# A change to a kernel

A Trainium2 kernel in raw Bass. Each change is traced through the code before it is run; then its result is given, and at the end why.

## The inputs

From the reference program:

~~~python
kernel_name = 'mk_seq_preln_d1_jaxref_r4_d938a2'
_drawn_inputs = setup_inputs
def setup_inputs(seed: int=0):
    np.random.seed(seed)
    _w = jnp.asarray
    def _L0_attn_setup():
        import jax, jax.numpy as jnp
        import numpy as np
        H = 1024
        D = H // 4
        key = jax.random.key(seed)
        k1, k2, k3, k4, k5 = jax.random.split(key, 5)
        x = jax.random.normal(k1, (4, 1024, H), dtype=jnp.float32)
        s_in = 1.0 / np.sqrt(H)
        Wqkv = jax.random.normal(k2, (H, 3 * D), dtype=jnp.float32) * s_in
        bqkv = jax.random.normal(k3, (3 * D,), dtype=jnp.float32) * 0.01
        Wo = jax.random.normal(k4, (D, H), dtype=jnp.float32) * (1.0 / np.sqrt(D))
        bo = jax.random.normal(k5, (H,), dtype=jnp.float32) * 0.01
        return {'x': x, 'Wqkv': Wqkv, 'bqkv': bqkv, 'Wo': Wo, 'bo': bo}
    _L0_attn_in = _L0_attn_setup()
    def _L0_ffn_setup():
        import jax, jax.numpy as jnp
        import numpy as np
        HID, INT, LAT, NE, K = (1024, 2048, 512, 8, 2)
        LN_EPS = 1e-05
        def _layernorm(x, gamma, beta):
            mu = jnp.mean(x, axis=-1, keepdims=True)
            var = jnp.var(x, axis=-1, keepdims=True)
            return (x - mu) * jax.lax.rsqrt(var + LN_EPS) * gamma + beta
        key = jax.random.key(seed)
        ks = jax.random.split(key, 8)
        s = lambda d: 1.0 / np.sqrt(d)
        return {'hidden_states': jax.random.normal(ks[0], (4, 512, HID), jnp.float32), 'gate_w': jax.random.normal(ks[1], (HID, NE), jnp.float32) * s(HID), 'up_w': jax.random.normal(ks[2], (HID, INT), jnp.float32) * s(HID), 'down_w': jax.random.normal(ks[3], (INT, HID), jnp.float32) * s(INT), 'fc1_w': jax.random.normal(ks[4], (HID, LAT), jnp.float32) * s(HID), 'fc2_w': jax.random.normal(ks[5], (LAT, HID), jnp.float32) * s(LAT), 'expert_w': jax.random.normal(ks[6], (LAT, LAT), jnp.float32), 'ln_gamma': jnp.ones((HID,), jnp.float32), 'ln_beta': jnp.zeros((HID,), jnp.float32)}
    _L0_ffn_in = _L0_ffn_setup()
    _d = {'L0_attn_x': _L0_attn_in['x'], 'L0_attn_Wqkv': _L0_attn_in['Wqkv'], 'L0_attn_bqkv': _L0_attn_in['bqkv'], 'L0_attn_Wo': _L0_attn_in['Wo'], 'L0_attn_bo': _L0_attn_in['bo'], 'L0_ffn_gate_w': _L0_ffn_in['gate_w'], 'L0_ffn_up_w': _L0_ffn_in['up_w'], 'L0_ffn_down_w': _L0_ffn_in['down_w'], 'L0_ffn_fc1_w': _L0_ffn_in['fc1_w'], 'L0_ffn_fc2_w': _L0_ffn_in['fc2_w'], 'L0_ffn_expert_w': _L0_ffn_in['expert_w'], 'L0_ffn_ln_gamma': _L0_ffn_in['ln_gamma'], 'L0_ffn_ln_beta': _L0_ffn_in['ln_beta']}
    _x0 = _d['L0_attn_x']
    _d['L0_attn_x'] = jax.random.normal(jax.random.fold_in(jax.random.key(seed), 1), (2, 2048, 1024), dtype=_x0.dtype)
    del _x0
    return _d
def setup_inputs(seed=0):
    import zlib
    import numpy as np
    out = dict(_drawn_inputs(seed))
    spreads = {'L0_ffn_ln_gamma': (1.0, 0.2), 'L0_ffn_ln_beta': (0.0, 0.1)}
    factors = {'L0_attn_bqkv': 4.043, 'L0_attn_bo': 5.323}
    for name, (base, spread) in spreads.items():
        noise = np.random.default_rng([zlib.crc32(name.encode()), seed]).standard_normal(out[name].shape)
        drawn = base * np.exp(spread * noise) if base else spread * noise
        out[name] = jnp.asarray(drawn.astype(out[name].dtype))
    for name, factor in factors.items():
        out[name] = (out[name] * factor).astype(out[name].dtype)
    return out
~~~

## The kernel

This version passes the check below. Parts that the changes do not touch are left out, as marked.

~~~python
from contextlib import ExitStack
import concourse.bass as bass
from concourse import mybir
ALU = mybir.AluOpType
ACT = mybir.ActivationFunctionType
AX = mybir.AxisListType
F32 = mybir.dt.float32
F32R = mybir.dt.float32r
I32 = mybir.dt.int32
H = 1024
S = 2048
NB = 2
# ... lines 13 to 23 left out
    def __init__(self, sem, keys, by=1, parts=1):
        self.sem, self.by, self.parts, self.n = sem, by, parts, 0
# ... lines 26 to 31 left out
    def up(self, key):
        assert self.keys[self.n // self.parts] == key, (key, self.keys[self.n // self.parts])
        self.n += 1
        return self.sem, self.by
# ... lines 36 to 38 left out
    def up(self):
        self.n += 1
        return self.sem, 1
# ... lines 42 to 45 left out
        self.eng, self.met = eng, {}
    def wait_ge(self, sem, value):
        if self.met.get(id(sem), 0) < value:
            self.met[id(sem)] = value
            self.eng.wait_ge(sem, value)
# ... lines 51 to 77 left out
def layer(nc, x, wqkv, bqkv, wo, bo, gate, upw, down0, down1, expt, fc2, gamma, beta, quad_c,
          x1d, x2d, qd, kd, vd, e2d, ups, downs, out):
    ctx = ExitStack()
    with ctx:
        def sem(name):
            return ctx.enter_context(nc.semaphore(name))
        def ev(name, keys, by=1, parts=1):
            return Event(sem(name), keys, by, parts)
        def dma(name, keys, parts=1):
            return Event(sem(name), keys, 16, parts)
# ... lines 88 to 144 left out
        pturn = sb("pturn", [128, 2048], 180)
# ... lines 146 to 155 left out
        xq = {(a, u): sb(f"xq{a}{u}", [128, 4, 512], 16 * u + 8 * a) for a in range(2) for u in range(2)}
        def xbuf(name, kb):
            return [sb(name + p, [128, 4, 512], kb + d, F32R) for p, d in (("h", 0), ("l", 8))]
        xopA, xopB, xopC = xbuf("xopA", 112), xbuf("xopB", 192), xbuf("xopC", 164)
        xop_first = {(0, 1): xbuf("xop01", 16), (0, 2): xbuf("xop02", 64)}
        xop_next = {1: xbuf("xop1", 92), 2: xbuf("xop2", 72)}
        hq = {"11": sb("hq11", [128, 10, 512], 92), "12": sb("hq12", [128, 10, 512], 32),
              "21": sb("hq21", [128, 10, 512], 52), "22": sb("hq22", [128, 10, 512], 72)}
        def pair(name, kb):
            return [sb(name + p, [128, 512], kb + d, F32R) for p, d in (("h", 0), ("l", 2))]
        hring = [pair(f"hr{i}", 192 + 4 * i) for i in range(3)]
        wring = [pair(f"wr{i}", kb) for i, kb in enumerate((180, 184, 128))]
        spare = [0, 4, 8, 12, 16, 20, 24, 76, 52, 56, 28, 112, 116, 120, 124, 84, 72, 60, 64, 68]
        wlast = [pair(f"wz{i}", spare[i]) for i in range(10)]
        hlast = [pair(f"hz{i}", spare[10 + i]) for i in range(10)]
        stageF = [sb(f"stf{i}", [128, 512], 208 + 2 * i) for i in range(3)]
        gam = sb("gam", [128, 1024], 132)
        bet = sb("bet", [128, 1024], 160)
        oq = {n: sb(n, [128, 4, 512], kb) for n, kb in (("o11", 136), ("oe", 144), ("o21", 152), ("ox", 172))}
        xia, xib = sb("xia", [128, 16, 256], 112), sb("xib", [128, 16, 256], 136)
        xr = [sb("xr0", [128, 1024], 164), sb("xr1", [128, 1024], 168)]
        xrl = {4: xr[0], 5: xr[1], 6: sb("xr6", [128, 1024], 188), 7: sb("xr7", [128, 1024], 108)}
        xrl.update({t: sb(f"xrz{t}", [128, 1024], 92 + 4 * t) for t in range(4)})
        sbc = sb("sbc", [128, 2, 512], 188)
        sx = sb("sx", [128, 16, 32], 214)
        xf = x.rearrange("b s h -> (b s) h")
        of = out.rearrange("b s h -> (b s) h")
        STG = [("et", 0), ("f2", 0, 0), ("f2", 0, 1), ("et", 1), ("f2", 1, 0), ("f2", 1, 1), ("et", 2),
               ("f2", 2, 0), ("f2", 2, 1), ("f2", 3), ("et", 3), ("w", 1, 0), ("w", 2, 0), ("w", 1, 1),
               ("w", 2, 1), ("w", 0, 0), ("w", 0, 1)]
        STG_DVE = [("et", 0), ("f2", 0, 0), ("f2", 0, 1), ("f2", 1, 1), ("f2", 2, 1), ("et", 3)]
        SLAB_DVE = [(0, 0), (0, 1), (0, 2)] + [(c, 0) for c in range(1, 8)]
        SLABS = [(c, j) for c in range(8) for j in range(8)]
# ... lines 189 to 194 stand in the diff
        for i, s in enumerate((41, 43, 45, 47, 49, 51, 53, 58, 59, 60)):
            TURN.setdefault(LAST - 60 + s, []).append(LAST + i)
        WSEQ = [0, 1, 2] + [k for K in sorted(TURN) for k in TURN[K]]
        WAT = {K: i for i, K in enumerate(WSEQ)}
        W_DVE = [K for K in WSEQ if K >= LAST and K % 2]
        XKEYS = [(n, p, j) for n in range(NBK) for p in UP for j in range(4)]
        X_POOL = [k for k in XKEYS if k[0] == 0 and k[1] != 4]
        HOPS = [hop_order(n) for n in range(NBK)]
        HOPKEYS = [(n, i) for n in range(NBK) for _, i in HOPS[n]]
        H_POOL = [(n, i) for n in range(NBK - 1) for s, i in HOPS[n] if 36 <= s < 60 and s % 2 == 0]
        H_SUMS = {}
        for n in range(NBK):
            fin = n == NBK - 1
            for s in range(70):
                H_SUMS[n, s] = [(name, c) for c in range(10) for name, at in
                                (("S2", 3 + 6 * c // 5), ("S4", 14 + c if fin else 14 + 11 * c // 10),
                                 ("S3", 19 + c if fin else 24 + 13 * c // 10)) if at == s]
        def acts(n):
            own = [(n, "11", c) for c in range(10)] if n == 0 else []
            return own + [(n, "22" if c < 6 else "21", c) for c in range(10)]
        def fins(n):
            own = [(n, "11", c) for c in range(10)] if n else []
            return own + [(n, "21" if c < 6 else "22", c) for c in range(10)] + [(n, "12", c) for c in range(10)]
        e2_bank = {(lt, hh): 2 * lt + hh if lt < 3 else 7 - hh for lt in range(4) for hh in range(2)}
        p_e2 = ev("p_e2", [k for k in e2_bank])
        p_stat = ev("p_stat", [(c, x) for c in range(8) for x in "ab"])
        p_qk = ev("p_qk", [(c, ct) for c in range(8) for ct in range(4)])
        p_v = ev("p_v", [k for c in range(8) for k in [(c, t, 7) for t in range(3)] + [(c, 3, j) for j in range(8)]])
        p_bob = ev("p_bob", [0])
        p_s = ev("p_s", [(g, kb) for g in GS for kb in QUARTERS])
        p_pv = ev("p_pv", [(C, d) for C in PAIRS for d in range(2)])
        p_wo = ev("p_wo", [(C, u) for C in PAIRS for u in QUARTERS])
        p_up = ev("p_up", [(n, s) for n in range(NBK) for s in range(70)])
# ... lines 228 to 239 left out
        a_exp = ev("a_exp", [(g, kb) for g in GS for kb in QUARTERS])
        a_pt = ev("a_pt", [(g, u) for g in GS for u in QUARTERS])
# ... lines 242 to 265 left out
        v_mx = ev("v_mx", [(g, kb) for g in GS for kb in QUARTERS])
        v_nm = ev("v_nm", GS)
        v_tp = ev("v_tp", [(g, kb) for g in GS for kb in QUARTERS])
        v_sum = ev("v_sum", GS)
        v_rinv = ev("v_rinv", GS)
# ... lines 271 to 295 left out
        v_mean = ev("v_mean", range(NBK))
        v_rs3 = ev("v_rs3", list(range(NBK)) + ["t01", "t23"])
        v_fin = ev("v_fin", [(n, t) for n in range(NBK - 1) for t in range(8)] + [(NBK - 1, 4), (NBK - 1, 5)])
        v_last = ev("v_last", [("add", 0), ("add", 1), ("mean", 1), ("add", 2), ("mean", 2), (0, 0), (0, 1), (1, 0),
                               ("add", 3), ("mean", 3), (2, 0), (3, 0), (3, 1)])
        g_chain = Chain(sem("g_chain"))
        g_stg = ev("g_stg", [k for k in STG if k not in STG_DVE])
        g_norm = ev("g_norm", [0])
        g_slab = ev("g_slab", [k for k in SLABS if k not in SLAB_DVE])
        g_prep = ev("g_prep", [(i, k) for i in range(40) if i % 3 != 2 for k in range(3)])
        g_wo = ev("g_wo", [0])
        g_xadd = ev("g_xadd", GS, 1, 2)
        g_pt = ev("g_pt", [(g, u) for g in GS for u in QUARTERS if (g, u) not in PT_DVE])
        g_x2 = ev("g_x2", GS)
        g_w = ev("g_w", [K for K in WSEQ if K not in W_DVE])
        g_x = ev("g_x", X_POOL)
        g_xs = ev("g_xs", [(0, "T1", i) for i in range(2)])
        g_hs = ev("g_hs", [(n, *k) for n in range(NBK - 1) for s in range(70) for k in H_SUMS[n, s]])
        g_hop = ev("g_hop", H_POOL)
        g_xb = ev("g_xb", [(n, t) for n in range(NBK - 1) for t in range(8)]
                  + [(NBK - 1, t) for t in (4, 5, 6, 7, 0, 1, 2, 3)])
        g_mid = ev("g_mid", [(6, 0), (6, 1), (7, 0), (7, 1), (0, 1), (1, 0), (1, 1), (2, 0), (2, 1), (3, 1)])
        g_fin = ev("g_fin", [(6, 0), (6, 1), (7, 0), (7, 1), (1, 1), (2, 1)])
        d_cst = dma("d_cst", [0], 2)
        d_xh = dma("d_xh", [0], 4)
        d_xi = [dma(f"d_xi{i}", [c for c in range(8) if c % 2 == i], 4) for i in range(2)]
        d_st = [dma(f"d_st{i}", STG[i::5]) for i in range(5)]
        d_e2 = dma("d_e2", range(4), 2)
        d_pb = [dma(f"d_pb{b}", [k for i in range(b, 40, 5) for k in ([(i, 0), (i, 1)] if i >= 20 else [(i, 1)])])
                for b in range(5)]
        d_ps = [dma(f"d_ps{b}", range(b, 40, 5)) for b in range(5)]
        d_ksp = dma("d_ksp", range(4), 2)
        d_vsp = dma("d_vsp", range(4), 2)
        d_qsp = dma("d_qsp", range(8), 2)
# ... lines 330 to 336 stand in the diff
        d_x1 = [dma(f"d_x1{i}", range(i, 32, 2)) for i in range(2)]
        d_x2 = [dma(f"d_x2{i}", range(i, 32, 2)) for i in range(2)]
        d_in = [dma(f"d_in{u}", [(0, 3)] * (u == 0) + [(n, k) for n in range(1 - u, NBK) for k in range(4)], 4)
                for u in range(2)]
        d_sf = [dma(f"d_sf{i}", WSEQ[i::3]) for i in range(3)]
        d_gate = dma("d_gate", [0])
        d_gb = dma("d_gb", [0, 1])
        d_xr = [dma(f"d_xr{t}", range(NBK)) for t in range(8)]
        d_out = [dma(f"d_out{t}", list(range(NBK - 1)) + [(NBK - 1, hh) for hh in range(2 if t < 4 else 1)])
                 for t in range(8)]
        def stg_lo(k):
            return v_stg[k] if k in v_stg else g_stg[k]
        def slab_lo(c, j):
            return v_slab[c, j] if (c, j) in v_slab else g_slab[c, j]
        def prep_done(i, k=2):
            return v_prep[i, k] if i % 3 == 2 else g_prep[i, k]
        def pt_lo(g, u):
            return v_pt[g, u] if (g, u) in v_pt else g_pt[g, u]
        def w_lo(K):
            return v_w[K] if K in v_w else g_w[K]
        def x_lo(n, p, j):
            return v_x[n, p, j] if (n, p, j) in v_x else g_x[n, p, j]
        def hop_lo(n, i):
            return v_hop[n, i] if (n, i) in v_hop else g_hop[n, i]
        def hop_at(n, p, c):
            return hop_lo(n, 10 * DOWN[n].index(p) + c)
        def h_sum(n, name, c):
            return v_hs[n, name, c] if (n, name, c) in v_hs else g_hs[n, name, c]
        def h_fin(n, q, c):
            return v_hf[n, q, c] if (n, q, c) in v_hf else a_act[n, q, c]
        def x_sum(n, name, j):
            return v_xs[n, name, j // 2] if (n, name, j // 2) in v_xs else g_xs[n, name, j // 2]
        def x_from(n, p, j):
            if p in (1, 2, 3):
                return v_t2[n, int(p == 3), j if p == 1 else 4 + j]
            return x_sum(n, {6: "T2", 7: "T3", 5: "T1", 4: "T4"}[p], j)
        def h_from(n, p, c):
            if p in (1, 2, 4):
                return h_fin(n, {1: "11", 2: "12", 4: "22"}[p], c)
            return h_sum(n, {6: "S2", 3: "S4", 7: "S3", 5: "S1"}[p], c)
        def pe_slot(K):
            n, k = divmod(K, PER)
            return p_up[n, k] if k < 70 else p_dn[n, k - 70, 3]
        def up_freed(n, s):
            p, c = UP[s // 10], s % 10
            return a_e[n, c] if p == 1 else v_up[n, p, c]
        def s_freed(g, kb):
            return v_stt[(g - 3) // 2, kb] if g in (15, 31) and kb >= 2 else a_exp[g, kb]
        def tok(g):
            return 2048 * ORDER[g // 16] + 128 * (g % 16)
        def rows(n, u):
            return 2048 * ORDER[n // 2] + 1024 * (n % 2) + 512 * u
        def land(g):
# ... lines 390 to 395 stand in the diff
            if C in (6, 14):
                return (4, 5, 2, 3)[u]
            return ((4, 5, 7, 6) if C == 15 else (6, 4, 5, 7))[u]
        def x2_of(n, u):
            return (XI[0], xib)[u] if n == 0 else xia
        x_at = {1: (0, 0), 2: (1, 0), 6: (0, 0), 3: (1, 1), 7: (0, 1), 5: (0, 0), 4: (1, 0)}
        x_sums = {"T3": ((0, 1), (1, 1), (0, 1), ALU.subtract), "T2": ((0, 0), (0, 1), (0, 0), ALU.add),
                  "T4": ((1, 0), (0, 0), (1, 0), ALU.subtract), "T1": ((0, 0), (1, 1), (0, 0), ALU.subtract)}
        h_of = {1: "11", 2: "12", 6: "11", 3: "12", 7: "11", 4: "22", 5: "21"}
        h_sums = {"S1": ("21", "21", "22", ALU.add), "S2": ("11", "21", "11", ALU.subtract),
                  "S4": ("12", "12", "11", ALU.subtract), "S3": ("11", "22", "11", ALU.subtract)}
        def xop_of(n, p):
            if p in (1, 2):
                return xop_next[p] if n else xop_first[n, p]
            return xopA if p in (6, 7, 4) else xopB if n else xopC
        def w_of(K):
            return wlast[K - LAST] if K >= LAST else wring[K % 3]
        def hslot(n, i):
            return hlast[i - 60] if n == NBK - 1 and i >= 60 else hring[(70 * n + i) % 3]
        def o_of(n, t, hh):
            if hh == 0:
                return oq["o11" if t < 4 else "o21"][:, t % 4, :]
            return oq["oe" if (t < 4) == (n == NBK - 1) else "ox"][:, t % 4, :]
        def up_bank(n, s):
            return ((4, 5, 6, 0, 1, 2, 3) if n else range(7))[s % 7]
        def stg_parts(k):
            t = stageA[STG.index(k) % 5]
            if k[0] == "et":
                return eth[:, k[1], :], etl[:, k[1], :], t[:, 0:512]
            if k[0] == "f2":
                a, b = (0, 1024) if len(k) == 2 else (512 * k[2], 512 * k[2] + 512)
                return f2h[:, k[1], a:b], f2l[:, k[1], a:b], t[:, 0:b - a]
            part, half = k[1:]
            cols = slice(256 * part, 256 * part + 256)
            return (wh[:, 4 * half:4 * half + 4, cols], wl[:, 4 * half:4 * half + 4, cols],
                    t[:, :].rearrange("p (a b) -> p a b", a=4))
        def slab_parts(j):
            return xh[:, j, :], xl[:, j, :], XT[j % 4][:, :]
        def qk_parts(c, ct):
            d = ct % 2
            if ct >= 2:
                return kT[0][:, c % 4, d, :], kT[1][:, c % 4, d, :], ps[:, ct, :]
            return qst[:, :, 0, d, :], qst[:, :, 1, d, :], ps[:, ct, :].rearrange("p (c t) -> p c t", c=2)
        def v_bank(c, t):
            return (4, 5, 7)[t % 3 if c < 7 else t % 2]
        def v_parts(c, t):
            k = 4 * (c % 4) + t
            return (vv[0][:, :, k, :], vv[1][:, :, k, :],
                    ps[:, v_bank(c, t), 0:256].rearrange("p (d c) -> p d c", d=2))
        def pt_parts(g, u):
            src = land(g)[:, :].rearrange("p (i s b) -> p s i b", i=4, b=32)[:, 4 * u:4 * u + 4]
# ... lines 447 to 452 stand in the diff
            hi, lo = w_of(K)
            return hi[:, :], lo[:, :], stageF[WAT[K] % 3][:, :]
        def x_parts(n, p, j):
            hi, lo = xop_of(n, p)
            return hi[:, j, :], lo[:, j, :], xq[x_at[p]][:, j, :]
        def hop_parts(n, i):
            hi, lo = hslot(n, i)
            return hi[:, :], lo[:, :], hq[h_of[DOWN[n][i // 10]]][:, i % 10, :]
        block = ctx.enter_context(nc.Block())
        @block.sync
        def _(eng):
            w = Waits(eng)
            def load_cut(dst, done, key, src, g0=0, g1=16):
                for i in range(4):
                    eng.dma_start(dst[32 * i:32 * i + 32, g0:g1, :],
                                  src[32 * g0:32 * g1, 256 * i:256 * i + 256].rearrange("(g b) h -> b g h", b=32)
                                  ).then_inc(*done.up(key))
            def load_stage(k):
                i = STG.index(k)
                if i >= 5:
                    w.wait_ge(*stg_lo(STG[i - 5]))
                src = {"et": lambda a: expt[a // 2, :, 512 * (a % 2):512 * (a % 2) + 512],
                       "f2": lambda a, h=None: fc2[a] if h is None else fc2[a, :, 512 * h:512 * h + 512],
                       "w": lambda part, half: wqkv[2 * part + half]}[k[0]](*k[1:])
                eng.dma_start(stageA[i % 5][:, 0:src.shape[-1]], src).then_inc(*d_st[i % 5].up(k))
            def prep_load(i):
                b, (c, half) = i % 5, divmod(i, 2)
                cols = slice(256 * half, 256 * half + 256)
                for k in (("w", 1, 1), ("w", 2, 1), ("w", 0, 0), ("w", 0, 1)):
                    w.wait_ge(*stg_lo(k))
                if i >= 5:
                    w.wait_ge(*d_ps[b][i - 5])
                if c < 10:
                    eng.dma_start(pb[b][:, :, :], upw[c][:, :, cols]).then_inc(*d_pb[b].up((i, 1)))
                    return
                c -= 10
                eng.dma_start(pb[b][:, 0:2, :], down0[c][:, :, cols]).then_inc(*d_pb[b].up((i, 0)))
                if c >= 6:
                    w.wait_ge(*d_e2[3])
                eng.dma_start(pb[b][:, 2:4, :], (down1[c] if c < 6 else e2d[c - 6])[:, :, cols]
                              ).then_inc(*d_pb[b].up((i, 1)))
            def prep_store(i):
                b, (c, half) = i % 5, divmod(i, 2)
                w.wait_ge(*prep_done(i))
                eng.dma_start((ups[c] if c < 10 else downs[c - 10])[:, :, 256 * half:256 * half + 256],
                              pb[b][:, :, :]).then_inc(*d_ps[b].up(i))
            def prep(c, slot):
                for n in PREP[c, slot]:
                    i, k = divmod(n, 3)
                    if n == 0:
                        for first in range(3):
                            prep_load(first)
                    if k == 0 and i:
                        prep_store(i - 1)
                    if k == 1 and i + 3 < 40:
                        prep_load(i + 3)
                    if n == 119:
                        prep_store(39)
            def qload(C):
                qc = 8 * ORDER[C // 8] + C % 8
                w.wait_ge(*d_qsp[qc // 2])
                eng.dma_start(qs[C % 2][:, :, :, :].rearrange("p l d c -> p (l d c)").bitcast(F32),
                              qd[qc].rearrange("p l d c -> p (l d c)")).then_inc(*d_q[C % 2].up(C))
            def shuffle(g):
                for h in (g - 1, g - 2):
                    if h >= 0 and land(h) is land(g):
                        w.wait_ge(*pt_lo(h, 2))
                        w.wait_ge(*pt_lo(h, 3))
                if g == 0:
# ... lines 522 to 534 stand in the diff
                    if C == 0:
                        w.wait_ge(*d_qsp[7])
                        w.wait_ge(*slab_lo(7, 7))
                        w.wait_ge(*slab_lo(7, 6))
                    else:
                        w.wait_ge(*v_stt[C - 1, 2 * i + 1])
                    eng.dma_start(xt[i][:, :], xf[tok(g):tok(g) + 128, :]).then_inc(*d_x[i].up(g))
            def store1(C):
                for i in range(2):
                    g = 2 * C + i
                    w.wait_ge(*v_stt[C, 2 * i + 1])
                    eng.dma_start(x1d[tok(g):tok(g) + 128, :], x1t[i][:, :]).then_inc(*d_x1[i].up(g))
            def store2(C, i):
                g = 2 * C + i
                w.wait_ge(*g_x2[g])
                eng.dma_start(cut(C, x2d[tok(g):tok(g) + 128, :]), x2n[C][i]).then_inc(*d_x2[i].up(g))
            def load_k(kb):
                w.wait_ge(*p_s[15, kb])
                for p in range(2):
                    eng.dma_start(kT[p][:, kb, :, :].rearrange("p d c -> p (d c)").bitcast(F32),
                                  kd[p, kb]).then_inc(*d_kl[kb].up(0))
            def load_v(d):
                w.wait_ge(*p_pv[7, d])
                for p in range(2):
                    eng.dma_start(vv[p][:, d, :, :].rearrange("p k c -> p (k c)").bitcast(F32),
                                  vd[p, d].rearrange("p k c -> p (k c)")).then_inc(*d_vl[d].up(0))
            for k in STG[:3]:
                load_stage(k)
            load_cut(XI[0], d_xh, 0, xf, 0, 8)
            for k in STG[3:6]:
                load_stage(k)
            load_cut(XI[0], d_xi[0], 0, xf, 8, 16)
            eng.dma_start(quad[:, :], quad_c).then_inc(*d_cst.up(0))
            eng.dma_start(bias[:, :], bqkv).then_inc(*d_cst.up(0))
# ... lines 569 to 572 left out
            for c in range(8):
# ... lines 574 to 600 left out
                for t in range(4):
                    prep(c, 8 + t)
                    if c == 7 and t <= 1:
                        shuffle(t)
# ... lines 605 to 609 left out
            def fetch(i):
# ... lines 611 to 625 left out
                w.wait_ge(*pt_lo(30, 3))
# ... lines 627 to 637 left out
            for g in range(2, 34):
# ... lines 639 to 645 left out
                if g == 18:
                    shuffle(17)
# ... lines 648 to 650 left out
                if i == 0:
# ... lines 652 to 657 left out
                    if g < 32 and g != 16:
                        shuffle(g)
# ... lines 660 to 662 left out
                    if g == 30:
                        w.wait_ge(*pt_lo(29, 3))
                        load_x2(0, 0, 0, 4)
                    if g == 16:
                        load_v(0)
                        shuffle(16)
# ... lines 669 to 673 left out
                else:
                    if g < 32 and g != 17:
                        shuffle(g)
# ... lines 677 to 701 left out
            for n in range(NBK):
                fin = n == NBK - 1
                for s in range(70):
                    turnover(PER * n + s)
                    if n == 0:
                        if s in (0, 2, 4, 6):
                            for u in range(4):
                                w.wait_ge(*v_stt[15, u])
                            w.wait_ge(*pt_lo(31, 2))
                            w.wait_ge(*pt_lo(31, 3))
# ... lines 712 to 716 left out
                        if s == 12:
                            w.wait_ge(*v_tp[31, 3])
# ... lines 719 to 777 left out
            w.wait_ge(*d_e2[3])
            w.wait_ge(*d_qsp[7])
        @block.scalar
        def _(eng):
            w = Waits(eng)
            def stage_hi(k):
                hi, _, src = stg_parts(k)
                w.wait_ge(*d_st[STG.index(k) % 5][k])
                eng.copy(hi, src).then_inc(*a_stg.up(k))
            def e2_evac(lt):
                for hh in range(2):
                    w.wait_ge(*p_e2[lt, hh])
                    eng.copy(e2s[lt][:, 512 * hh:512 * hh + 512], ps[:, e2_bank[lt, hh], :]).then_inc(*a_e2.up((lt, hh)))
            def e2_store(lt):
                for hh in range(2):
                    w.wait_ge(*a_e2[lt, hh])
                for hh in range(2):
                    eng.dma_start(e2d[lt, :, hh, :], e2s[lt][:, 512 * hh:512 * hh + 512]).then_inc(*d_e2.up(lt))
            def slab_hi(c, j):
                hi, _, src = slab_parts(j)
                w.wait_ge(*v_turn[c, j])
                if c:
                    w.wait_ge(*p_v[c - 1, 3, j])
                eng.copy(hi, src).then_inc(*a_slab.up((c, j)))
            def exps(g):
                w.wait_ge(*v_nm[g])
                if g:
                    w.wait_ge(*v_tp[g - 1, 3])
                    w.wait_ge(*v_sum[g - 1])
                for i in range(35, 40):
                    w.wait_ge(*d_ps[i % 5][i])
                for kb in range(4):
                    eng.activation(prob[:, 512 * kb:512 * kb + 512], ps[:, kb, :], ACT.Exp, bias=nm[:, 0:1],
                                   scale=1.0 / 16, accum_out=rs[:, kb:kb + 1]).then_inc(*a_exp.up((g, kb)))
# ... lines 812 to 818 stand in the diff
                    if g == 31:
                        w.wait_ge(*d_x2[0][26])
                        w.wait_ge(*d_x2[1][27])
                    eng.copy(hi, src).then_inc(*a_pt.up((g, u)))
            def at_hi(C, d):
                hi, _, src = at_parts(d)
                w.wait_ge(*p_pv[C, d])
                if C:
                    w.wait_ge(*p_wo[C - 1, 3])
                w.wait_ge(*d_qsp[7])
                eng.copy(hi, src).then_inc(*a_at.up((C, d)))
            def w_hi(K):
                hi, _, src = w_parts(K)
# ... lines 832 to 838 stand in the diff
                    w.wait_ge(*p_up[NBK - 1, 69])
                else:
                    w.wait_ge(*hop_at(NBK - 1, 5, 9))
                eng.copy(hi, src).then_inc(*a_w.up(K))
            def x_hi(n, p, j):
                hi, _, src = x_parts(n, p, j)
                w.wait_ge(*x_from(n, p, j))
                eng.copy(hi, src).then_inc(*a_x.up((n, p, j)))
            def hop_hi(n, i):
                hi, _, src = hop_parts(n, i)
                p, c = DOWN[n][i // 10], i % 10
                w.wait_ge(*h_from(n, p, c))
                if n == NBK - 1 and i >= 67:
                    w.wait_ge(*hop_at(n, 5, 9))
                elif n == NBK - 1 and i >= 60:
                    w.wait_ge(*p_up[n, 69])
                    w.wait_ge(*hop_at(n, 4, 9))
                    w.wait_ge(*h_sum(n, "S3", 9))
                elif i >= 3:
                    w.wait_ge(*p_dn[n, i - 3, 3])
                elif n:
                    w.wait_ge(*p_up[n, 59])
                else:
                    w.wait_ge(*v_t2[0, 0, 7])
                eng.copy(hi, src).then_inc(*a_hop.up((n, i)))
            def turnover(K):
                for k in TURN.get(K, ()):
                    w_hi(k)
            def squared(n, s):
                if s == 0:
                    return
                p, c = UP[(s - 1) // 10], (s - 1) % 10
                if p == 2 and n == 0:
                    q, ready = "11", v_up[n, 2, c]
                elif p == 5 and c < 6:
                    q, ready = "22", v_up[n, 5, c]
                elif p == 5:
                    q, ready = "21", v_up[n, 5, c, "21"]
# ... lines 877 to 879 left out
                w.wait_ge(*ready)
# ... lines 881 to 889 left out
            for c in range(8):
                for j in range(8):
                    if j == 0:
                        slab_hi(c, 2)
                    if j + 3 < 8:
                        slab_hi(c, j + 3)
                    if c == 0 and j == 0:
                        for lt in range(2, 4):
                            e2_evac(lt)
                        for lt in range(2):
                            e2_store(lt)
                    if c == 0 and j == 2:
                        for lt in range(2, 4):
                            e2_store(lt)
                    if c == 0 and j in (3, 4):
                        stage_hi(("w", 0, j - 3))
                for ct in (2, 3, 0, 1):
                    hi, _, src = qk_parts(c, ct)
                    if ct >= 2 and c >= 4:
                        w.wait_ge(*d_ksp[c - 4])
                    if ct >= 2 and c == 0:
                        w.wait_ge(*d_e2[3])
                    if ct < 2 and c:
                        w.wait_ge(*d_qsp[c - 1])
                    w.wait_ge(*p_qk[c, ct])
                    eng.activation(hi, src, ACT.Identity, bias=bias[:, ct:ct + 1], scale=1.0).then_inc(*a_qk.up((c, ct)))
                for t in range(4):
                    if c < 7 and t == 3:
                        for j in range(2):
                            slab_hi(c + 1, j)
                    hi, _, src = v_parts(c, t)
                    w.wait_ge(*p_v[c, t, 7])
                    if c >= 4:
                        w.wait_ge(*d_vsp[c - 4])
                    if c == 0:
                        w.wait_ge(*d_e2[3])
# ... lines 926 to 931 stand in the diff
                if g == 17:
                    at_hi(pc, 1)
                if g == 2:
                    pt_hi(1)
                    exps(2)
                    w.wait_ge(*d_wo[0])
                    w.wait_ge(*p_v[7, 3, 7])
                    eng.copy(woh[:, :, :], wos[:, :, :]).then_inc(*a_wo.up(0))
                elif g < 32 and g not in (16, 18):
                    exps(g)
                    if g == 31:
                        at_hi(pc, 0)
                    if g % 2 and g != 17:
# ... lines 945 to 950 stand in the diff
                    if g == 18:
                        pt_hi(17)
                        exps(18)
                    if g == 32:
                        w.wait_ge(*p_s[31, 3])
                        for j in range(4):
                            x_hi(0, 1, j)
                    if g != 30:
                        at_hi(pc, 0)
                    if g == 32:
                        w_hi(0)
                    if g == 16:
                        exps(16)
                else:
                    if g == 33:
                        at_hi(pc, 1)
                        w_hi(1)
# ... lines 968 to 973 stand in the diff
                    turnover(PER * n + s)
                    squared(n, s)
                    if s < 10:
                        w.wait_ge(*p_up[n, s])
                        eng.copy(hq["12"][:, s, :], ps[:, up_bank(n, s), :]).then_inc(*a_e.up((n, s)))
                    if n == 0:
                        if 5 <= s < 9:
                            w.wait_ge(*p_pv[14, 1])
                            x_hi(0, 2, s - 5)
                        if 14 <= s < 18:
                            x_hi(0, 6, s - 14)
                    elif 10 <= s < 14:
                        w.wait_ge(*v_t2[n, 1, 7])
                        x_hi(n, 6, s - 10)
                    if s in (19, 21, 23, 25):
                        if n:
                            w.wait_ge(*p_dn[n - 1, 69, 3])
                        else:
                            for i in range(2):
                                w.wait_ge(*d_x2[i][30 + i])
                                w.wait_ge(*d_x1[i][30 + i])
                                w.wait_ge(*g_x2[30 + i])
                        x_hi(n, 3, (s - 19) // 2)
                    if 31 <= s < 35:
                        w.wait_ge(*p_up[n, 29])
                        x_hi(n, 7, s - 31)
                    if 40 <= s < 44:
                        w.wait_ge(*p_up[n, 39])
                        x_hi(n, 5, s - 40)
                    if 50 <= s < 54:
                        w.wait_ge(*p_up[n, 49])
                        x_hi(n, 4, s - 50)
                    if s >= 67:
# ... lines 1007 to 1067 left out
        def _(eng):
# ... lines 1069 to 1072 left out
            def low(parts, ready, done):
                hi, lo, src = parts
                w.wait_ge(*ready)
# ... lines 1076 to 1142 left out
                    i, k = divmod(n, 3)
                    if i % 3 != 2:
                        continue
                    a = [pb[i % 5][:, x, :] for x in range(4)]
                    if k == 0:
                        w.wait_ge(*d_pb[i % 5][i, 1])
                        if i < 20:
                            last = chain(eng.tensor_tensor(a[0], a[0], a[2], ALU.subtract))
                            w.wait_ge(*last)
                            eng.tensor_tensor(a[2], a[2], a[3], ALU.add).then_inc(*v_prep.up((i, 0)))
                        else:
                            last = chain(eng.tensor_tensor(a[0], a[1], a[0], ALU.subtract))
                            w.wait_ge(*last)
                            eng.tensor_tensor(a[1], a[3], a[1], ALU.subtract).then_inc(*v_prep.up((i, 0)))
                    elif k == 1:
                        w.wait_ge(*v_prep[i, 0])
                        eng.tensor_tensor(a[3], a[3], a[0], ALU.subtract).then_inc(*v_prep.up((i, 1)))
                    else:
                        w.wait_ge(*v_prep[i, 1])
                        o, x, y = (1, 1, 3) if i < 20 else (2, 3, 2)
                        eng.tensor_tensor(a[o], a[x], a[y], ALU.subtract).then_inc(*v_prep.up((i, 2)))
            def row_max(g, kb):
                w.wait_ge(*p_s[g, kb])
                if g:
                    w.wait_ge(*v_nm[g - 1])
                eng.reduce_max(mx[:, kb:kb + 1], ps[:, kb, :], AX.X).then_inc(*v_mx.up((g, kb)))
            def neg_max(g):
                w.wait_ge(*v_mx[g, 3])
                if g:
                    w.wait_ge(*a_exp[g - 1, 3])
                last = chain(eng.reduce_max(nm[:, 4:5], mx[:, 0:4], AX.X))
                w.wait_ge(*last)
                eng.tensor_scalar(nm[:, 0:1], nm[:, 4:5], -1.0 / 16, None, ALU.mult).then_inc(*v_nm.up(g))
            def turn_p(g, kb):
# ... lines 1177 to 1183 stand in the diff
            def sums(g):
                w.wait_ge(*a_exp[g, 3])
                eng.reduce_sum(rs[:, 4:5], rs[:, 0:4], AX.X).then_inc(*v_sum.up(g))
                w.wait_ge(*v_sum[g])
                if g >= 8:
                    w.wait_ge(*v_stt[g // 2 - 4, 2 * (g % 2) + 1])
                eng.reciprocal(rinv[:, g % 8:g % 8 + 1], rs[:, 4:5]).then_inc(*v_rinv.up(g))
            def pt_low(g, u):
                low(pt_parts(g, u), a_pt[g, u], v_pt.up((g, u)))
            def at_low(C, d):
                low(at_parts(d), a_at[C, d], v_at.up((C, d)))
            def residual(C, u):
                i, hh = divmod(u, 2)
                g, cols = 2 * C + i, slice(512 * hh, 512 * hh + 512)
                w.wait_ge(*p_wo[C, u])
                w.wait_ge(*g_xadd[g])
                w.wait_ge(*v_rinv[g])
                if g >= 2:
                    w.wait_ge(*d_x1[i][g - 2])
                    w.wait_ge(*g_x2[g - 2])
                eng.scalar_tensor_tensor(x1t[i][:, cols], ps[:, wo_bank(C, u), :], rinv[:, g % 8:g % 8 + 1],
                                         xt[i][:, cols], ALU.mult, ALU.add).then_inc(*v_stt.up((C, u)))
                w.wait_ge(*v_stt[C, u])
                eng.bn_stats(st2[:, i, hh, :], x1t[i][:, cols]).then_inc(*v_st2.up((C, u)))
            ln2_last = [None]
            def ln2(C, *steps):
                for step in steps:
                    if step < 2:
                        w.wait_ge(*v_st2[C, 3])
                        ln2_last[0] = chain(eng.bn_aggr(mv2[:, step, :],
                                                        st2[:, step, :, :].rearrange("p a b -> p (a b)")))
                    elif step == 2:
                        w.wait_ge(*ln2_last[0])
# ... lines 1217 to 1355 left out
            def down_sum(n, p, o, x, op, *ready):
                i = DOWN[n].index(p)
                for t in range(4):
                    w.wait_ge(*p_dn[n, 10 * i + 9, t])
                    for r in ready:
# ... lines 1361 to 1701 left out
            def final(t, hh, ready, rst):
                z, cols, buf = o_of(n, t, hh), slice(512 * hh, 512 * hh + 512), xrl[t]
                w.wait_ge(*ready)
# ... lines 1705 to 1734 left out
        def _(eng):
            w = Waits(eng)
            def low(parts, ready, done):
                hi, lo, src = parts
                w.wait_ge(*ready)
# ... lines 1740 to 1963 left out
        def _(eng):
# ... lines 1965 to 1985 left out
            for a, b, ready in ((eth, f2h, a_stg["f2", 0, 0]), (etl, f2h, stg_lo(("et", 0))),
                                (eth, f2l, stg_lo(("f2", 0, 0)))):
                w.wait_ge(*ready)
                for lt in range(4):
                    eng.matmul(ps[:, e2_bank[lt, 0], :], a[:, 0, 128 * lt:128 * lt + 128], b[:, 0, 0:512],
                               start=a is eth and b is f2h, stop=False)
# ... lines 1992 to 2068 left out
            def pv(C, d):
# ... lines 2070 to 2077 left out
                for u in range(4):
                    for i in range(2):
                        w.wait_ge(*pt_lo(2 * C + i, u))
# ... lines 2081 to 2222 left out
    up = interleave(_np.concatenate([v["L0_ffn_up_w"], v["L0_ffn_fc1_w"]], axis=1))
# ... lines 2224 to 2255 left out
~~~

## The check

Each version is built for the chip and then run in the instruction-level simulator with its race detector on. The run must end, and the outputs must be finite and agree with the reference within bounds. A version can fail by a data race, a semaphore race, a deadlock, NaN or inf, wrong values, a read of memory that it has not written, or a refusal by the build. The simulator fills memory that was never written with NaN and refuses most reads of bytes that still belong to an earlier tile. The race detector takes semaphore waits and drains, with what follows from them, as order. Queue order serves between TensorE's matmuls and transposes, except in the row-tile case below; on another engine it does not order a compute instruction's write after an earlier compute instruction's read, whatever the distance. It also counts as data races, when nothing orders them, two engines on one PSUM bank and 32-partition quadrant, reads included; two matmuls from different row tiles of one tiling mode into one bank and quadrant; and two Pool instructions in which different Q7 cores both read or both write the same 16 partitions, the cores being counted from each operand's start partition. A wait on an engine's compute instruction covers its earlier compute instructions. Most reads of SBUF or PSUM bytes last written under another tensor's name are refused, padding included.

## Change 1, to the kernel above

~~~diff
--- before.py
+++ after.py
@@ -189,6 +189,7 @@
         PREP = prep_steps()
         PT_DVE = [(0, 1), (0, 3), (1, 0), (1, 2), (15, 0), (15, 2), (31, 0), (31, 2)]
         GS = range(32)
+        SH_ACT = [g for g in range(4, 32) if g not in (16, 17, 18)]
         PAIRS = range(16)
         QUARTERS = range(4)
         TURN = {K: [K + 3] for K in range(LAST - 3)}
@@ -330,7 +331,9 @@
         d_q = [dma(f"d_q{i}", range(i, 16, 2)) for i in range(2)]
         d_bo = dma("d_bo", [0])
         d_wo = dma("d_wo", [0])
-        d_sh = [dma(f"d_sh{h}", [g for g in GS if h == 0 or g in (1, 15, 17, 31)], 4) for h in range(2)]
+        d_sh = [dma(f"d_sh{h}", [(g, q) for g in GS if h == 0 or g in (1, 15, 17, 31) for q in range(2) if q == 0
+                                 or g not in SH_ACT], 2) for h in range(2)]
+        d_sa = [dma(f"d_sa{h}", [g for g in SH_ACT if h == 0 or g in (15, 31)], 2) for h in range(2)]
         d_kl = [dma(f"d_kl{kb}", [0], 2) for kb in range(4)]
         d_vl = [dma(f"d_vl{d}", [0], 2) for d in range(2)]
         d_x = [dma(f"d_x{i}", range(i, 32, 2)) for i in range(2)]
@@ -390,6 +393,8 @@
             return pland[g % 2 if g < 31 else 2]
         def halves(g):
             return 2 if g in (1, 15, 17, 31) else 1
+        def turned(g, h=0):
+            return [d_sh[h][g, 0], d_sa[h][g] if g in SH_ACT else d_sh[h][g, 1]]
         def cut(C, a):
             return a.rearrange("p (k c) -> p k c", c=128) if C == 13 else a
         def wo_bank(C, u):
@@ -447,6 +452,10 @@
             hi, lo = (pt[g // 2 % 2][p][:, 4 * u:4 * u + 4, 128 * (g % 2):128 * (g % 2) + 128]
                       .rearrange("p s (i b) -> p s i b", b=32) for p in range(2))
             return hi, lo, src
+        def shuffle_parts(g, h, i):
+            n = 16 // halves(g)
+            return (land(g)[:, 512 * i + 32 * n * h:512 * i + 32 * n * (h + 1)],
+                    pturn[32 * i:32 * i + 32, :].rearrange("p (k s) -> p k s", k=4)[:, :, 32 * n * h:32 * n * (h + 1)])
         def at_parts(d):
             return aT[0][:, d, :], aT[1][:, d, :], ps[:, 6 + d, 0:256]
         def w_parts(K):
@@ -522,13 +531,11 @@
                     w.wait_ge(*slab_lo(7, 4))
                     w.wait_ge(*slab_lo(7, 5))
                     w.wait_ge(*stg_lo(("w", 2, 0)))
-                n = 16 // halves(g)
                 for h in range(halves(g)):
                     w.wait_ge(*v_tp[g, 4 * (h + 1) // halves(g) - 1])
-                    for i in range(4):
-                        eng.dma_start(land(g)[:, 512 * i + 32 * n * h:512 * i + 32 * n * (h + 1)],
-                                      pturn[32 * i:32 * i + 32, :].rearrange("p (k s) -> p k s", k=4)
-                                      [:, :, 32 * n * h:32 * n * (h + 1)]).then_inc(*d_sh[h].up(g))
+                    for i in range(2 if g in SH_ACT else 4):
+                        dst, src = shuffle_parts(g, h, i)
+                        eng.dma_start(dst, src).then_inc(*d_sh[h].up((g, i // 2)))
             def xload(C):
                 for i in range(2):
                     g = 2 * C + i
@@ -812,7 +819,8 @@
             def pt_hi(g):
                 for u in range(4):
                     hi, _, src = pt_parts(g, u)
-                    w.wait_ge(*d_sh[u // 2 if halves(g) == 2 else 0][g])
+                    for ready in turned(g, u // 2 if halves(g) == 2 else 0):
+                        w.wait_ge(*ready)
                     if g >= 4:
                         w.wait_ge(*p_pv[g // 2 - 2, 1])
                     w.wait_ge(*p_v[7, 3, 7])
@@ -832,7 +840,8 @@
                 w.wait_ge(*d_sf[WAT[K] % 3][K])
                 if K < 3:
                     for h in range(2):
-                        w.wait_ge(*d_sh[h][31])
+                        for ready in turned(31, h):
+                            w.wait_ge(*ready)
                 elif K < LAST:
                     w.wait_ge(*pe_slot(K - 3))
                 elif K < LAST + 7:
@@ -926,6 +935,16 @@
                     eng.copy(hi, src).then_inc(*a_v.up((c, t)))
                     if c == 7 and t <= 1:
                         exps(t)
+            def shuffle(g):
+                for h in (g - 1, g - 2):
+                    if land(h) is land(g):
+                        w.wait_ge(*pt_lo(h, 2))
+                        w.wait_ge(*pt_lo(h, 3))
+                for h in range(halves(g)):
+                    w.wait_ge(*v_tp[g, 4 * (h + 1) // halves(g) - 1])
+                    for i in range(2, 4):
+                        dst, src = shuffle_parts(g, h, i)
+                        eng.dma_start(dst, src).then_inc(*d_sa[h].up(g))
             pt_hi(0)
             for g in range(2, 34):
                 pc = g // 2 - 1
@@ -945,6 +964,8 @@
                         at_hi(pc, 1)
                     if g not in (15, 31):
                         pt_hi(g - 1)
+                        if g in SH_ACT:
+                            shuffle(g)
                 if g in (16, 32):
                     pt_hi(g - 1)
                 if g % 2 == 0:
@@ -968,6 +989,7 @@
                         w_hi(2)
                     if g in (15, 31):
                         pt_hi(g - 1)
+                        shuffle(g)
             for n in range(NBK):
                 fin = n == NBK - 1
                 for s in range(70):
@@ -1177,7 +1199,8 @@
                 w.wait_ge(*a_exp[g, kb])
                 if g:
                     for h in range(halves(g - 1)):
-                        w.wait_ge(*d_sh[h][g - 1])
+                        for ready in turned(g - 1, h):
+                            w.wait_ge(*ready)
                 eng.transpose(pturn[:, :].rearrange("p (k s b) -> p s k b", k=4, b=32)[:, 4 * kb:4 * kb + 4],
                               prob[:, 512 * kb:512 * kb + 512].rearrange("q (s a k) -> q s k a", k=4, a=32)
                               ).then_inc(*v_tp.up((g, kb)))
~~~

### Trace

**Step 1. The diff in order.**
- Hunk 1 adds `SH_ACT`: g = 4..15 and 19..31.
- Hunk 2 rekeys `d_sh[h]` from `g` with 4 parts to `(g, q)` with 2 parts, dropping `(g, 1)` for g in `SH_ACT`. It adds `d_sa[h]`, 2 parts.
- Hunk 3 adds `turned(g, h)`, which returns two waits.
- Hunk 4 adds `shuffle_parts`, with slices of `land(g)` and `pturn`.
- Hunk 5 makes the sync `shuffle` issue 2 or 4 DMAs, incrementing `(g, i // 2)`.
- Hunks 6 and 7 put both waits of `turned` into `pt_hi` and `w_hi` (K < 3).
- Hunk 8 adds a scalar `shuffle(g)` for i = 2, 3.
- Hunks 9 and 10 call it after `pt_hi(g - 1)`.
- Hunk 11 makes `turn_p` wait on `turned(g - 1, h)`.

**Step 2. Are the slices unchanged?** With halves = 1, n = 16. For i = 0 the destination is `land[:, 0:512]` and the source is `pturn[0:32]` viewed as [32, 4, 512]. For i = 3 they are `land[:, 1536:2048]` and `pturn[96:128]`. With halves = 2, n = 8, and h = 1 gives columns 256:512 of each block. These are the removed expressions. Each byte is written once, for g in `SH_ACT` by i = 0, 1 on sync and i = 2, 3 on scalar. DMAs from both engines are plain SBUF copies with no cast, which HWDGE allows.

**Step 3. Do the key assertions hold?** `up` checks `self.keys[self.n // self.parts]`. The `d_sh[0]` keys run (0,0), (0,1), (1,0), (1,1), (2,0), (2,1), (3,0), (3,1), (4,0), (5,0) and so on. `shuffle(0)` increments (0,0) twice and (0,1) twice, and `shuffle(4)` increments (4,0) twice. At the middle, (15,0), (16,0), (16,1), (17,0), (17,1), (18,0), (18,1), (19,0) follow the order of the sync calls: 16 in iteration 16, then 17 and 18 in iteration 18. The `d_sh[1]` keys are (1,0), (1,1), (15,0), (17,0), (17,1), (31,0), matching issue order. `d_sa[0]` takes 4..15 and 19..31, and `d_sa[1]` takes 15 and 31. The scalar calls come in that order, with 15 and 31 in the odd branch. The assertions hold.

**Step 4. Are the scalar DMAs ordered against `land`?** For g = 6, `land(6)` is `pland[0]`, last used by g = 4. The new code waits `pt_lo(4, 2)` and `pt_lo(4, 3)`, as sync does, and those lows follow the highs through `a_pt`. For g = 31, `pland[2]` is neither 30's nor 29's buffer. Its address is left out, so earlier aliases of those bytes cannot be checked.

**Step 5. Is `pturn` protected?** The scalar waits `v_tp[g, 3]`, or `v_tp[g, 1]` first when there are two halves, before the matching reads. `turn_p(g + 1)` waits on `d_sh[h][g, 0]` and `d_sa[h][g]`, so the overwrite follows both engines' reads. `pt_hi(g)` has the same pair before it reads `land(g)`.

**Step 6. Can the scalar queue block itself?** In iteration 4 it runs `exps(4)`, `pt_hi(3)`, `shuffle(4)`, then `at_hi(1, 0)`. `v_tp[4, 3]` needs `a_exp[4, 3]`, already issued, and `turned(3, 0)`, which sync supplies entirely. In iteration 5, `exps(5)` needs `v_tp[4, 3]`, which is already met; `shuffle(5)` comes before `exps(6)`. For odd g, `at_hi(pc, 1)` ahead of the shuffle has already needed `pt_lo(g - 2)`. For even g other than 30, `at_hi(pc, 0)` right behind it needs that same low. The new early wait there is `v_tp[g, 3]` ahead of `at_hi(pc, 0)`. A cycle would need VectorE to run `at_low(pc, 0)` before `turn_p(g, 3)`. The call order on VectorE is left out, so no cycle is shown.

**Step 7. The end of the row loop.** Iteration 15 runs `exps(15)`, `at_hi(6, 1)`, `pt_hi(14)`, `shuffle(15)`, and iteration 16's `pt_hi(15)` can then be met. Rows 16, 17 and 18 stay on sync, so `exps(16)`, `pt_hi(17)` and `exps(18)` need no scalar shuffle of those rows. In iteration 31 `shuffle(31)` precedes `pt_hi(31)` and `w_hi(0)`, so their waits are supplied.

**Step 8. What do the two waits of `turned` mean on one semaphore?** Take g = 0, which is not in `SH_ACT`. Each key stands for 2 DMAs of 16, so (0,0) is value 32 and (0,1) is 64. Sync issues four DMAs back to back on `d_sh0`:
~~~
for i in range(2 if g in SH_ACT else 4):
    eng.dma_start(dst, src).then_inc(*d_sh[h].up((g, i // 2)))
~~~
No wait stands between i = 1 and i = 2. `turned(0, 0)` makes scalar and VectorE wait for 32 and then for 64. `Waits.wait_ge` drops only values already met, so the wait for 32 is emitted. Before the change the only value waited on for this group was 64, the sum of all four.

**Step 9. Can different increments meet 32?** The Trainium skill's DMA page states that completion is not FIFO per issuing engine, and that with DMAs in flight on one semaphore, one's early increments can fill another's count. So DMAs 2 and 3, or partial counts of all four, can satisfy the wait meant for DMAs 0 and 1. Nothing orders the increments of i = 2, 3 after that wait. This is a semaphore race at g = 0, repeated for 1, 2, 3, 16, 17 and 18.

**Step 10. Does the second wait make it harmless?** For data, yes: after 64 all four have landed, so neither `pturn` nor `land` is touched early. The wait for 32 itself can still be met by different increments, which the check names as a failure in its own right. The surrounding code separates such groups: the two parts of chunk 0's load use `d_xh` and `d_xi[0]`, and the `kT` and `vv` reloads have one semaphore per piece. For g in `SH_ACT`, (g,0) has only its own two DMAs in flight, since `v_tp[g]` follows `turned(g - 1)`. Those rows are clean.

**Step 11. Weighing.** The slices, keys and buffer reuse close on printed lines, except for the left-out address of `pland[2]`, and a deadlock is not shown. The fault met first should be the intermediate wait on `d_sh0` for row 0, present on every schedule because the four DMAs are never separated. The remaining doubt is whether the detector objects to a wait followed at once by the full one. The forecast is a semaphore race, with no wrong data behind it.

Verdict before the run: it fails with a semaphore race (chance of passing: 30 in 100).

### Result

The version failed with a semaphore race.

~~~text
SemaphoreRace: DVE (I-7049) waits for semaphore $215 d_sh0 >= 32, which can be met by SP (I-551) (incremented it to 16), SP (I-552) (incremented it to 32) and also by SP (I-553) (incremented it to 48), SP (I-554) (incremented it to 64): on hardware the wait may pass after either.
~~~

## Trying a fix

Steps 8 to 10 found this fault: DVE's wait for d_sh0 >= 32 comes from turned, and SP's I-551 to I-554 reach 16, 32, 48, 64 unseparated. All users share turned, so outside SH_ACT it must return only the full count, key (g, 1).

~~~diff
--- before.py
+++ after.py
@@ -395,5 +395,5 @@
             return 2 if g in (1, 15, 17, 31) else 1
         def turned(g, h=0):
-            return [d_sh[h][g, 0], d_sa[h][g] if g in SH_ACT else d_sh[h][g, 1]]
+            return [d_sh[h][g, 0], d_sa[h][g]] if g in SH_ACT else [d_sh[h][g, 1]]
         def cut(C, a):
             return a.rearrange("p (k c) -> p k c", c=128) if C == 13 else a
~~~

Rows 0 to 3 and 16 to 18 again wait only for all four transfers of a half, while the other rows keep one semaphore per issuing queue. Keys and totals stay unchanged. A hidden second fault remains possible: the scalar DMAs may lack an order that SP had from left-out waits, chiefly for pland[2] at row 31, or VectorE's unseen order may close a cycle. Neither is shown, so passing is the likelier outcome. Chance of passing: 80 in 100.

The patched version passed the check.

The run confirms that the reported race is gone and that no fault hidden behind it shows in the simulator; the patched version was not run on a chip. The patch drops a wait that the wait for the full count right behind it makes redundant, and adds no order. The patched program is therefore held by the same counts as the failed one, so only the check sees a difference. Both queues still issue their share of the rows in `SH_ACT`, so nothing of the change is given up.

## Why change 1 failed

The deciding rule is the one in the message, and the Trainium skill's DMA page agrees: a wait must not be one that different increments can meet. The increments of the third and fourth DMA are ordered neither after the wait for 32 nor after the increments that it counts. Before the change the four DMAs of a half had one key of four parts, so only their full sum was awaited.

On a chip the wait for 32 could pass early, yet every user of `turned` goes on to wait for the full count before touching `pturn` or `land`. By the code only the checker objects to this fault; no chip run is shown.

The trace in hindsight. The forecast before the first run was right. Step 9 decided it, resting on step 8, which noticed that `Waits` still emits the lower wait; both hold. The message names VectorE, one of the two consumers given in step 8. It settles the doubt left in step 11: the detector does object to an intermediate wait followed at once by the full one. Step 6 left the VectorE call order open and step 4 left the address of `pland[2]` open, both on left-out lines. The patched version keeps the same scalar `shuffle` calls and passes the check, so neither doubt became a failure in the simulator.

To carry over. When a group of DMAs on one semaphore is split into smaller keys, check for each row every wait that uses an intermediate key, even if a wait for the full count follows. The increments of the later DMAs must be ordered after that wait, or after the increments that it counts.
